# Rescheduling the gathered-row sums, their clean-up and the buffer refills among the one-hot chunks on the vector and scalar engines

A Trainium2 kernel in raw Bass, reviewed for correctness before it was run.

## The reference

~~~python
import numpy as np
import jax
import jax.numpy as jnp
def _softmax(x, axis=-1):
    return jax.nn.softmax(x, axis=axis)
def _gelu(x):
    return jax.nn.gelu(x, approximate=True)
def _silu(x):
    return jax.nn.silu(x)
def _sigmoid(x):
    return jax.nn.sigmoid(x)
def _layernorm(x, axis=-1, eps=1e-05):
    m = jnp.mean(x, axis=axis, keepdims=True)
    v = jnp.var(x, axis=axis, keepdims=True)
    return (x - m) / jnp.sqrt(v + eps)
def _scatter_add(tgt, idx, src, axis=0):
    return tgt.at[idx].add(src)
def _segment_sum(src, seg, n):
    return jax.ops.segment_sum(src, seg, n)
kernel_name = 'mk_rec_standalone_d1_rec_r8_12985b'
def setup_inputs(seed: int=0):
    np.random.seed(seed)
    _w = jnp.asarray
    def _rec_inputs():
        import jax
        import jax.numpy as jnp
        _rk = jax.random.key(seed)
        r_ids = jax.random.randint(jax.random.fold_in(_rk, 1), (512, 32, 20), 0, 12500, jnp.int32)
        r_lengths = jax.random.randint(jax.random.fold_in(_rk, 2), (512, 32), 0, 21, jnp.int32)
        return (r_ids, r_lengths)
    r_ids, r_lengths = _rec_inputs()
    def _L0_rec_setup():
        import jax, jax.numpy as jnp
        import numpy as np
        B, F, V, L, E = (512, 32, 12500, 20, 64)
        key = jax.random.key(seed)
        k1, k2, k3 = jax.random.split(key, 3)
        ids = jax.random.randint(k1, (B, F, L), 0, V, dtype=jnp.int64)
        lengths = jax.random.randint(k2, (B, F), 0, L + 1, dtype=jnp.int64)
        tables = jax.random.normal(k3, (F, V, E), dtype=jnp.float32) * 0.02
        return {'ids': ids, 'lengths': lengths, 'tables': tables}
    _L0_rec_all = _L0_rec_setup()
    _L0_rec_in = {k: v for k, v in _L0_rec_all.items() if k in ('tables',)}
    del _L0_rec_all
    return {'r_ids': r_ids, 'r_lengths': r_lengths, 'L0_rec_tables': _L0_rec_in['tables']}
def reference(r_ids, r_lengths, L0_rec_tables):
    import jax
    import jax.numpy as jnp
    def _L0_rec_ref(ids, lengths, tables):
        import jax, jax.numpy as jnp
        import numpy as np
        B, F, V, L, E = (512, 32, 12500, 20, 64)
        F_, V_, E_ = tables.shape
        Bq, _, L_ = ids.shape
        flat = tables.reshape(F_ * V_, E_)
        offs = jnp.arange(F_, dtype=ids.dtype)[None, :, None] * V_
        emb = flat[ids + offs]
        mask = (jnp.arange(L_) < lengths[..., None]).astype(emb.dtype)
        pooled = jnp.einsum('bfle,bfl->bfe', emb, mask)
        out = pooled.reshape(Bq, F_ * E_)
        return jnp.nan_to_num(out)
    y = _L0_rec_ref(r_ids, r_lengths, L0_rec_tables)
    return y
_drawn_inputs = setup_inputs
def setup_inputs(seed=0):
    import zlib
    import numpy as np
    out = dict(_drawn_inputs(seed))
    spreads = {}
    factors = {}
    for name, (base, spread) in spreads.items():
        noise = np.random.default_rng([zlib.crc32(name.encode()), seed]).standard_normal(out[name].shape)
        drawn = base * np.exp(spread * noise) if base else spread * noise
        out[name] = jnp.asarray(drawn.astype(out[name].dtype))
    for name, factor in factors.items():
        out[name] = (out[name] * factor).astype(out[name].dtype)
    return out
~~~

## The kernel before

This version passed the check below.

~~~python
from contextlib import ExitStack
import concourse.bass as bass
from concourse import mybir
P = 128
M = 15
TRIO = 3
GROUP = 2 * TRIO
SETS = 3
PARTS = 3
CHUNKS = 7
PER_CHUNK = 6
LAG = 3
SLOW = 2
BUFFERS = 4
FIFTH = (0, 2, 1, 3, 4)
UP = (True, True, False, False, True)
BUFFER = (0, 1, 0, 2, 3)
SLOTS = len(BUFFER)
EARLY = 2
NEXT = ((2, 0), (1, 1), (0, 1), (3, 1), (4, 1))
SKIP = 1 << 22
DMA_SCRATCH = 15 * 1024
FMAX = 3.4028234663852886e38
MAGIC = 12582912.0
ALU = mybir.AluOpType
ACT = mybir.ActivationFunctionType
F32 = mybir.dt.float32
F16 = mybir.dt.float16
BF16 = mybir.dt.bfloat16
I32 = mybir.dt.int32
U8 = mybir.dt.uint8
AX_X = mybir.AxisListType.X
def geometry(B, V):
    J = -(-V // P)
    HALF = B // 2
    return J, HALF, 1 + CHUNKS * PER_CHUNK
def build_embedding_bag(nc, ids, lengths, tables, lookup_ids, lookup_lengths, lookup_place, ramps, triangle,
                        out_counted, out_gathered):
    B, F, L = ids.shape
    _, V, E = tables.shape
    J, HALF, GROUPS = geometry(B, V)
    G = F - M
    BLOCKS = B // P
    TILES = BLOCKS * G
    RANKS = TILES * P
    RECORD = L + 1
    WIDE = J * TRIO
    JC = J // CHUNKS
    CE = JC * E
    PADDED = GROUPS * GROUP
    N = M * 2 * GROUPS
    FULL, EXTRA = TILES // SLOTS, TILES % SLOTS
    TAKES = [FULL + (1 if k < EXTRA else 0) for k in range(SLOTS)]
    by_fifth = sorted(range(SLOTS), key=lambda k: FIFTH[k])
    FIRST = [sum(TAKES[m] for m in by_fifth[:FIFTH[k]]) for k in range(SLOTS)]
    COLUMN = [sum(TAKES[:k]) for k in range(SLOTS)]
    assert 0 < EXTRA and EXTRA >= EARLY and M - 2 <= FULL <= M and J % CHUNKS == 0 and PADDED >= HALF
    assert TRIO * L <= 64 and WIDE <= 512 and HALF == 2 * P and 2 * PARTS * E <= 512
    assert (M - 1) * V + J * P <= F * V and F * V + SKIP < 1 << 24
    table_rows = tables.rearrange("f v e -> (f v) e")
    sorted_records = nc.dram_tensor("sorted_records", (RANKS, RECORD), I32, kind="Internal").ap()
    counted_rows = out_counted.rearrange("(m p) n -> p m n", p=P)
    with ExitStack() as ctx:
        def sb(name, shape, dt):
            return ctx.enter_context(nc.sbuf_tensor(name, shape, dt))
        def psum(name, shape, dt):
            return ctx.enter_context(nc.psum_tensor(name, shape, dt))
        def sem(name):
            return ctx.enter_context(nc.semaphore(name))
        counts = [sb(f"counts{h}", [P, J, PADDED], BF16) for h in range(2)]
        table = sb("table", [P, PARTS, J * E], F32)
        onehot_p = sb("onehot_p", [P, PER_CHUNK // 2 + 1, P, 2], BF16)
        onehot_j = sb("onehot_j", [P, PER_CHUNK + 1, WIDE], BF16)
        ramp = sb("ramp", [P, 2 * P + WIDE], F16)
        place = sb("place", [P, 2], F32)
        p_of = sb("p_of", [P, N], U8)
        p_now = sb("p_now", [P, 2, GROUPS], F16)
        j_of = sb("j_of", [P, N], F16)
        pooled = sb("pooled", [P, BLOCKS * E], F32)
        row_now = sb("row_now", [P, BUFFERS, RECORD], I32)
        rows = sb("rows", [P, BUFFERS, L * E], F32)
        summed = sb("summed", [P, SLOTS * E], F32)
        place_summed = sb("place_summed", [P, SLOTS], I32)
        gathered = sb("gathered", [P, SLOTS * E], F32)
        place_now = sb("place_now", [P, SLOTS], I32)
        depth = sb("depth", [P, TILES], I32)
        arrival = sb("arrival", [P, TILES], I32)
        zero = sb("zero", [P, 1], F32)
        is_nan = sb("is_nan", [P, max(BLOCKS, SLOTS) * E], U8)
        rank = summed[:].bitcast(I32)[:, 0:TILES]
        FIRST_COLUMNS = slice(0, 2 * GROUPS)
        OTHER_COLUMNS = slice(2 * GROUPS, N)
        scratch = counts[1][:].rearrange("p a b -> p (a b)").bitcast(I32)
        at = [0]
        def piece(n, dt=I32):
            at[0] += n
            v = scratch[:, at[0] - n:at[0]]
            return v if dt == I32 else v.bitcast(dt)
        look_id, look_len = piece(N), piece(N)
        work_a, work_b = piece(N, F32), piece(N, F32)
        id_tile = piece(TILES * L).rearrange("p (k n) -> p k n", k=BLOCKS)
        len_tile = piece(TILES)
        first_row = piece(G * L).rearrange("p (f l) -> p f l", l=L)
        position = piece(G * L).rearrange("p (f l) -> p f l", l=L)
        masked = piece(G * L).rearrange("p (f l) -> p f l", l=L)
        value = piece(L + 1)
        last_rank = piece(TILES)
        length = piece(TILES, F32)
        has = piece((L + 1) * TILES, F32)
        until = piece((L + 1) * TILES, F32)
        before = piece(L + 1, F32)
        shift = piece(L + 1, F32)
        below = piece(L + 1, F32)
        rank_f, depth_f, arrival_f = piece(TILES, F32), piece(TILES, F32), piece(TILES, F32)
        halves = piece(P + L + 1).bitcast(F16)
        tri, has_sum, before_h = halves[:, 0:2 * P], halves[:, 2 * P:2 * P + L + 1], halves[:, 2 * P + L + 1:2 * (P + L + 1)]
        record_words = rows[:].rearrange("p s n -> p (s n)").bitcast(I32)[:, (BUFFERS * L * E - TILES * RECORD):]
        records = record_words.rearrange("p (t w) -> p t w", w=RECORD)
        pairs = [psum(f"pairs{s}", [P, 2, 512], F32) for s in range(SETS)]
        sums = [psum(f"sums{h}", [P, 512], F32) for h in range(2)]
        ramps_in = sem("ramps_in")
        first_lookups_in = sem("first_lookups_in")
        other_lookups_in = sem("other_lookups_in")
        gather_ids_in = sem("gather_ids_in")
        iotas_done = sem("iotas_done")
        prepared = sem("prepared")
        table_in = [sem(f"table_in{c}") for c in range(CHUNKS)]
        table_landed = sem("table_landed")
        rest_done = sem("rest_done")
        parts_ready = sem("parts_ready")
        table_used = sem("table_used")
        onehots_ready = sem("onehots_ready")
        counted = sem("counted")
        counts_saved = sem("counts_saved")
        sums_done = sem("sums_done")
        sums_read = sem("sums_read")
        p_now_ready = sem("p_now_ready")
        clean_step = sem("clean_step")
        waited = sem("waited")
        pooled_ready = sem("pooled_ready")
        pooled_stored = sem("pooled_stored")
        pooled_free = sem("pooled_free")
        lengths_in = sem("lengths_in")
        length_counts = sem("length_counts")
        ranked = sem("ranked")
        records_ready = sem("records_ready")
        records_out = sem("records_out")
        rows_zeroed = sem("rows_zeroed")
        records_gone = sem("records_gone")
        first_rows_in = sem("first_rows_in")
        depths_ready = sem("depths_ready")
        buffer_zeroed = [sem(f"buffer_zeroed{s}") for s in range(SLOTS)]
        row_now_in = [sem(f"row_now_in{s}") for s in range(SLOTS)]
        gathered_free = sem("gathered_free")
        fill_begun = sem("fill_begun")
        rows_in = [sem(f"rows_in{s}") for s in range(SLOTS)]
        added = sem("added")
        gathered_ready = sem("gathered_ready")
        gathered_stored = sem("gathered_stored")
        def group(f, h, c, i):
            return f * (2 * GROUPS) + c * PER_CHUNK + (h * GROUPS + i + 1)
        def buffer_p(i):
            return (0, 0) if i < 0 else (1 + i // 2, i % 2)
        def pair(h, i):
            return pairs[(h + i + 1) % SETS]
        def tile(b, k):
            return FIRST[k] + b if UP[k] else FIRST[k] + TAKES[k] - 1 - b
        def first_in_buffer(k):
            return BUFFER.index(BUFFER[k]) == k
        def known(n, below):
            return isinstance(n, int) and n < below
        block = ctx.enter_context(nc.Block())
        @block.sync
        def _(sp):
            sp.dma_start(look_id[:, FIRST_COLUMNS], lookup_ids[:, FIRST_COLUMNS]).then_inc(first_lookups_in, 16)
            sp.dma_start(look_len[:, FIRST_COLUMNS], lookup_lengths[:, FIRST_COLUMNS]).then_inc(first_lookups_in, 16)
            sp.dma_start(place[:], lookup_place).then_inc(ramps_in, 16)
            sp.dma_start(ramp[:], ramps).then_inc(ramps_in, 16)
            sp.dma_start(look_id[:, OTHER_COLUMNS], lookup_ids[:, OTHER_COLUMNS]).then_inc(other_lookups_in, 16)
            sp.dma_start(look_len[:, OTHER_COLUMNS], lookup_lengths[:, OTHER_COLUMNS]).then_inc(other_lookups_in, 16)
            sp.sem_inc(pooled_free, 1)
            def load(f, c):
                src = table_rows[bass.ds(f * V, J * P), :].rearrange("(p j) e -> p (j e)", j=J)
                sp.dma_start(table[:, 0, c * CE:(c + 1) * CE], src[:, c * CE:(c + 1) * CE]).then_inc(table_in[c], 16)
            def report(f, c):
                sp.wait_ge(table_in[c], f * 16 + 16)
                sp.sem_inc(table_landed, 1)
            def store(f):
                sp.wait_ge(pooled_ready, f + 1)
                sp.dma_start(counted_rows[:, :, bass.ds(f * E, E)],
                             pooled[:].rearrange("p (m e) -> p m e", e=E)).then_inc(pooled_stored, 16)
                sp.wait_ge(pooled_stored, f * 16 + 16)
                sp.sem_inc(pooled_free, 1)
            for c in range(CHUNKS):
                load(0, c)
            for c in range(CHUNKS):
                report(0, c)
            with sp.Fori(1, M) as f:
                for c in range(CHUNKS):
                    if c < CHUNKS - 1:
                        sp.wait_ge(table_used, (f - 1) * (CHUNKS - 1) + (c + 1))
                    else:
                        sp.wait_ge(sums_done, 2 * f)
                    load(f, c)
                    if c:
                        report(f, c - 1)
                report(f, CHUNKS - 1)
                store(f - 1)
            store(M - 1)
        @block.gpsimd
        def _(pool):
            for out, pattern, base, by in (
                (value, [[1, L + 1]], 0, 0),
                (first_row, [[V, G], [0, L]], M * V, 0),
                (position, [[0, G], [1, L]], 0, 0),
                (records[:, :, L], [[P, TILES]], 0, 1),
            ) + tuple(
                (last_rank[:, COLUMN[k]:COLUMN[k] + TAKES[k]], [[P if UP[k] else -P, TAKES[k]]], tile(0, k) * P + P - 1, 0)
                for k in range(SLOTS)
            ):
                nc.gpsimd.iota(out, pattern=pattern, base=base, channel_multiplier=by).then_inc(iotas_done, 1)
            last_row = pool.to_reg(F * V - 1)
            pool.sem_inc(gathered_free, 1)
            room = BUFFERS * L * E - TILES * RECORD
            all_rows = rows[:].rearrange("p s n -> p (s n)")
            nc.gpsimd.memset(all_rows[:, 0:room], 0.0).then_inc(rows_zeroed, 1)
            pool.wait_ge(records_ready, 1)
            for t in range(TILES):
                nc.gpsimd.indirect_dma_start(
                    out=sorted_records, out_offset=bass.IndirectOffsetOnAxis(ap=rank[:, t:t + 1], axis=0),
                    in_=records[:, t, :], in_offset=None).then_inc(records_out, 16)
            pool.wait_ge(records_out, 16 * TILES)
            for k in range(SLOTS):
                if first_in_buffer(k):
                    nc.gpsimd.dma_start(row_now[:, BUFFER[k], :],
                                        sorted_records[tile(0, k) * P:(tile(0, k) + 1) * P, :]).then_inc(first_rows_in, 16)
            nc.gpsimd.memset(record_words, 0).then_inc(records_gone, 1)
            pool.wait_ge(records_gone, 1)
            pool.wait_ge(rows_zeroed, 1)
            for k in range(SLOTS):
                if first_in_buffer(k):
                    pool.sem_inc(buffer_zeroed[k], 1)
            pool.wait_ge(depths_ready, 1)
            pool.wait_ge(first_rows_in, 16 * BUFFERS)
            def gather(b, k):
                pool.wait_ge(buffer_zeroed[k], b + 1)
                refills = b if first_in_buffer(k) else b + 1
                if not known(refills, 1):
                    pool.wait_ge(row_now_in[k], refills * 16)
                pool.sem_inc(fill_begun, 1)
                n = pool.value_load(depth[0:1, bass.ds(b + COLUMN[k], 1)], min_val=1, max_val=L)
                with ExitStack() as deeper:
                    for l in range(L):
                        if l:
                            deeper.enter_context(pool.If(n > l))
                        nc.gpsimd.indirect_dma_start(
                            out=rows[:, BUFFER[k], l * E:(l + 1) * E], out_offset=None, in_=table_rows,
                            in_offset=bass.IndirectOffsetOnAxis(ap=row_now[:, BUFFER[k], l:l + 1], axis=0),
                            bounds_check=last_row, oob_is_err=False).then_inc(rows_in[k], 16)
            def put(b, slots):
                pool.wait_ge(gathered_ready, b + 1)
                pool.sem_inc(fill_begun, 1)
                for k in range(slots):
                    nc.gpsimd.indirect_dma_start(
                        out=out_gathered, out_offset=bass.IndirectOffsetOnAxis(ap=place_now[:, k:k + 1], axis=0),
                        in_=gathered[:, k * E:(k + 1) * E], in_offset=None).then_inc(gathered_stored, 16)
            def free_gathered(b):
                pool.wait_ge(gathered_stored, (b + 1) * (16 * SLOTS))
                pool.sem_inc(gathered_free, 1)
            def batch(b, slots, first=False):
                for k in range(slots):
                    if k == 2 and not first:
                        put(b - 1, SLOTS)
                    if k == 4 and not first:
                        free_gathered(b - 1)
                    gather(b, k)
                if not first and slots < 3:
                    put(b - 1, SLOTS)
                if not first and slots < SLOTS:
                    free_gathered(b - 1)
            batch(0, SLOTS, first=True)
            with pool.Fori(1, FULL) as b:
                batch(b, SLOTS)
            batch(FULL, EXTRA)
            put(FULL, EXTRA)
            pool.wait_ge(gathered_stored, 16 * TILES)
        @block.scalar
        def _(act):
            act.dma_start(len_tile.rearrange("p (k f) -> p k f", k=BLOCKS),
                          lengths[:, M:F].rearrange("(k p) f -> p k f", p=P)).then_inc(lengths_in, 16)
            act.dma_start(tri, triangle).then_inc(lengths_in, 16)
            act.dma_start(id_tile, ids[:, M:F, :].rearrange("(k p) f l -> p k (f l)", p=P)).then_inc(gather_ids_in, 16)
            def save_counts(f, h, c, i):
                g = PER_CHUNK * c + (i + 1)
                act.wait_ge(counted, group(f, h, c, i) + 1)
                dst = counts[h][:, :, bass.ds(g * GROUP, GROUP)].rearrange("p j (t b) -> p t j b", t=2)
                src = pair(h, i)[:, :, 0:WIDE].rearrange("p t (j b) -> p t j b", b=TRIO)
                nc.scalar.activation(dst, src, ACT.Copy).then_inc(counts_saved, 1)
            def refill(b, k):
                act.wait_ge(added, b * SLOTS + (k + 1))
                n, later = NEXT[k]
                act.dma_start(row_now[:, BUFFER[k], :],
                              sorted_records[bass.ds(tile(b + later, n) * P, P), :]).then_inc(row_now_in[n], 16)
                nc.scalar.activation(rows[:, BUFFER[k], :], zero[:].to_broadcast([P, L * E]),
                                     ACT.Copy).then_inc(buffer_zeroed[n], 1)
            def feature(f):
                for h in range(2):
                    save_counts(f, h, 0, -1)
                    for lo, hi, back, slots in (((0, 1, 2, (1,)), (1, 4, 2, (2,)), (4, CHUNKS, 2, ())),
                                                ((0, 1, 2, (3, 4)), (1, 2, 1, (0,)), (2, CHUNKS, 1, ())))[h]:
                        with act.Fori(lo, hi) as c:
                            for i in range(PER_CHUNK):
                                save_counts(f, h, c, i)
                        for k in slots:
                            if not isinstance(f, int) or refilled(f - back, k):
                                refill(f - back, k)
            def refilled(b, k):
                n, later = NEXT[k]
                return 0 <= b < TAKES[k] and b + later < TAKES[n]
            for f in range(2):
                feature(f)
            with act.Fori(2, FULL) as f:
                feature(f)
            for f in range(FULL, M):
                feature(f)
            for b in range(M - 2, FULL + 1):
                for k in range(SLOTS):
                    if (b > M - 2 or k > 0) and refilled(b, k):
                        refill(b, k)
        @block.tensor
        def _(pe):
            def count(f, h, c, i):
                n = group(f, h, c, i)
                pe.wait_ge(onehots_ready, n + 1)
                free = n - (SETS - 2 if h == 0 and c == 0 and i < 1 else SETS - 1)
                if not known(free, 1):
                    pe.wait_ge(counts_saved, free)
                k, x = buffer_p(i)
                for t in range(2):
                    last = nc.tensor.matmul(pair(h, i)[:, t, 0:WIDE], onehot_p[64 * t:64 * t + 64, k, :, x],
                                            onehot_j[64 * t:64 * t + 64, i + 1, :], start=True, stop=True)
                last.then_inc(counted, 1)
            parts = table[:].bitcast(BF16).rearrange("p t (j e x) -> p t j e x", e=E, x=2)
            def multiply(h, j0, j1):
                for j in range(j0, j1):
                    for k in range(HALF // P):
                        last = nc.tensor.matmul(sums[h][:, k * PARTS * E:(k + 1) * PARTS * E],
                                                counts[h][:, j, k * P:(k + 1) * P], parts[:, :, j, :, 1],
                                                start=(j == 0 and k == 0), stop=(j == J - 1), skip_group_check=True)
                if j1 == J:
                    last.then_inc(sums_done, 1)
                elif h == 1 and j1 % JC == 0:
                    last.then_inc(table_used, 1)
            def phase(f, h, with_counts=True, with_products=True):
                if with_counts:
                    count(f, h, 0, -1)
                if with_products:
                    pe.wait_ge(counts_saved, group(f, h, 0, -1))
                    free = 2 * f + (h - 1)
                    if not known(free, 1):
                        pe.wait_ge(sums_read, free)
                for c in range(CHUNKS):
                    for i in range(PER_CHUNK):
                        if with_counts:
                            count(f, h, c, i)
                        if with_products:
                            if h == 1 and i == 0:
                                pe.wait_ge(parts_ready, f * CHUNKS + (c + 1))
                            multiply(1 - h, c * JC + i * JC // PER_CHUNK, c * JC + (i + 1) * JC // PER_CHUNK)
                    if c == 0 and not with_products:
                        rank_lengths()
            def rank_lengths():
                pe.wait_ge(length_counts, 1)
                nc.tensor.matmul(sums[0][:, 0:L + 1], tri[:, 0:P], has_sum, start=True, stop=False)
                nc.tensor.matmul(sums[0][:, 0:L + 1], tri[:, P:2 * P], before_h, start=False, stop=True)
                nc.tensor.matmul(sums[1][:, 0:L + 1], tri[:, P:2 * P], before_h, start=True, stop=True).then_inc(ranked, 1)
            phase(0, 0, with_products=False)
            phase(0, 1)
            with pe.Fori(1, M) as f:
                for h in range(2):
                    phase(f, h)
            phase(M, 0, with_counts=False)
        @block.vector
        def _(dve):
            done = [0]
            def step(ins):
                done[0] += 1
                ins.then_inc(prepared, 1)
                dve.wait_ge(prepared, done[0])
            def rows_of_block(k):
                idx = records[:, k * G:(k + 1) * G, 0:L]
                lens = len_tile[:, k * G:(k + 1) * G].unsqueeze(2).to_broadcast([P, G, L])
                nc.vector.tensor_tensor(masked, position, lens, ALU.is_ge)
                step(nc.vector.tensor_tensor(idx, id_tile[:, k, :].rearrange("p (f l) -> p f l", l=L), first_row, ALU.add))
                step(nc.vector.scalar_tensor_tensor(out=idx, in0=masked, scalar=float(SKIP), in1=idx,
                                                    op0=ALU.mult, op1=ALU.add))
            def by_value(x):
                return x.rearrange("p (v t) -> p v t", t=TILES)
            def over_tiles(x):
                return x.unsqueeze(2).to_broadcast([P, L + 1, TILES])
            def count_lengths():
                step(nc.vector.tensor_scalar(length, len_tile, 0.0, float(L), ALU.max, ALU.min))
                step(nc.vector.tensor_tensor(by_value(has), length.unsqueeze(1).to_broadcast([P, L + 1, TILES]),
                                             over_tiles(value), ALU.is_equal))
                step(nc.vector.tensor_tensor_scan(until, has, has, 0.0, ALU.add, ALU.max))
                ends = by_value(until)[:, :, TILES - 1]
                nc.vector.memset(before[:, 0:1], 0.0)
                step(nc.vector.tensor_copy(before[:, 1:L + 1], ends[:, 0:L]))
                nc.vector.tensor_copy(before_h, before)
                nc.vector.tensor_tensor(has_sum, ends, before, ALU.subtract).then_inc(length_counts, 1)
            def rank_bags():
                dve.wait_ge(ranked, 1)
                step(nc.vector.scalar_tensor_tensor(out=shift, in0=sums[0][:, 0:L + 1], scalar=-1.0, in1=before,
                                                    op0=ALU.add, op1=ALU.subtract))
                nc.vector.tensor_copy(below, sums[1][:, 0:L + 1])
                step(nc.vector.tensor_tensor(by_value(until), by_value(until), over_tiles(shift), ALU.add))
                step(nc.vector.tensor_tensor(until, until, has, ALU.mult))
                step(nc.vector.tensor_reduce(out=rank_f, in_=until.rearrange("p (v t) -> p t v", t=TILES),
                                             axis=AX_X, op=ALU.add))
                nc.vector.tensor_copy(rank, rank_f).then_inc(records_ready, 1)
            def find_depths():
                fits = has[:, 0:TILES * L].rearrange("p (t l) -> p t l", l=L)
                step(nc.vector.tensor_tensor(fits, below[:, 1:L + 1].unsqueeze(1).to_broadcast([P, TILES, L]),
                                             last_rank.unsqueeze(2).to_broadcast([P, TILES, L]), ALU.is_le))
                step(nc.vector.tensor_reduce(out=depth_f, in_=fits, axis=AX_X, op=ALU.add))
                step(nc.vector.tensor_scalar(depth_f, depth_f, 1.0, None, ALU.max))
                for k in range(SLOTS):
                    mine = slice(COLUMN[k], COLUMN[k] + TAKES[k])
                    nc.vector.tensor_tensor_scan(arrival_f[:, mine], depth_f[:, mine], depth_f[:, mine], 0.0, ALU.add, ALU.max)
                step(nc.vector.tensor_copy(depth[:], depth_f))
                step(nc.vector.tensor_scalar(arrival[:], arrival_f, 16.0, None, ALU.mult))
                dve.sem_inc(depths_ready, 1)
            def columns_of_lookups(part):
                a, b = work_a[:, part], work_b[:, part]
                step(nc.vector.tensor_scalar(a, look_id[:, part], 1.0 / J, 0.5 / J - 0.5, ALU.mult, ALU.add))
                step(nc.vector.tensor_scalar(b, a, MAGIC, MAGIC, ALU.add, ALU.subtract))
                nc.vector.tensor_copy(p_of[:, part], b)
                step(nc.vector.scalar_tensor_tensor(out=a, in0=b, scalar=-float(J), in1=look_id[:, part],
                                                    op0=ALU.mult, op1=ALU.add))
                step(nc.vector.tensor_scalar(b, a, float(TRIO), place[:, 1:2], ALU.mult, ALU.add))
                step(nc.vector.scalar_tensor_tensor(out=j_of[:, part], in0=look_len[:, part], scalar=place[:, 0:1], in1=b,
                                                    op0=ALU.is_gt, op1=ALU.mult))
            def between(c):
                if c == 0:
                    dve.wait_ge(iotas_done, 4 + SLOTS)
                    dve.wait_ge(lengths_in, 32)
                    count_lengths()
                elif c <= 2:
                    if c == 1:
                        dve.wait_ge(gather_ids_in, 16)
                    for k in range((c - 1) * BLOCKS // 2, c * BLOCKS // 2):
                        rows_of_block(k)
                elif c == 3:
                    rank_bags()
                elif c == 5:
                    dve.wait_ge(other_lookups_in, 32)
                    columns_of_lookups(OTHER_COLUMNS)
                elif c == 6:
                    find_depths()
            ramp_twice = ramp[:, 0:2 * P].rearrange("p (n x) -> p n x", x=2)
            def onehots(f, h, c, i):
                n = group(f, h, c, i)
                free = n - (PER_CHUNK - 2) if i % 2 == 0 else n - (PER_CHUNK - 1)
                if not known(free, 1):
                    dve.wait_ge(counted, free)
                k, x = buffer_p(i)
                if i < 0:
                    nc.vector.tensor_scalar(onehot_p[:, k, :, x], ramp_twice[:, :, 0], p_of[:, bass.ds(n, 1)], None,
                                            ALU.is_equal)
                elif x == 0:
                    mine = p_now[:, h, bass.ds(c * PER_CHUNK + (i + 1), 2)]
                    nc.vector.tensor_tensor(onehot_p[:, k, :, :], ramp_twice,
                                            mine.unsqueeze(1).to_broadcast([P, P, 2]), ALU.is_equal)
                nc.vector.tensor_scalar(onehot_j[:, i + 1, :], ramp[:, 2 * P:], j_of[:, bass.ds(n, 1)], None,
                                        ALU.is_equal).then_inc(onehots_ready, 1)
            def start_half(f, h):
                nc.vector.tensor_copy(p_now[:, h, :], p_of[:, bass.ds(group(f, h, 0, -1), GROUPS)]).then_inc(p_now_ready, 1)
                onehots(f, h, 0, -1)
                dve.wait_ge(p_now_ready, 2 * f + (h + 1))
                dve.sem_inc(waited, 1)
            def upper_halves(t):
                return table[:, t, :].bitcast(BF16).rearrange("p (n x) -> p n x", x=2)[:, :, 1]
            def cut_rest(f, c, part, parts, k):
                sl = bass.ds(c * CE + part * CE // parts, CE // parts)
                if part == 0:
                    dve.wait_ge(table_landed, f * CHUNKS + c + 1)
                nc.vector.tensor_tensor(table[:, 1, sl], table[:, 0, sl], upper_halves(0)[:, sl],
                                        ALU.subtract).then_inc(rest_done, 1)
            def cut_low(f, c, part, parts, k):
                sl = bass.ds(c * CE + part * CE // parts, CE // parts)
                dve.wait_ge(rest_done, f * (CHUNKS + SLOW) + k + 1)
                cut = nc.vector.tensor_tensor(table[:, 2, sl], table[:, 1, sl], upper_halves(1)[:, sl], ALU.subtract)
                if part == parts - 1:
                    cut.then_inc(parts_ready, 1)
            def nan_to_num(y, x, k):
                w = x.shape[1]
                nc.vector.tensor_tensor(is_nan[:, 0:w], x, x, ALU.not_equal).then_inc(clean_step, 1)
                nc.vector.tensor_scalar(y, x, FMAX, -FMAX, ALU.min, ALU.max).then_inc(clean_step, 1)
                dve.wait_ge(clean_step, k * 2 + 2)
                dve.sem_inc(waited, 1)
                return nc.vector.copy_predicated(y, is_nan[:, 0:w], zero[:].to_broadcast([P, w]))
            def read_sums(f, h):
                dve.wait_ge(sums_done, 2 * f + (h + 1))
                if h == 0:
                    dve.wait_ge(pooled_free, f + 1)
                nc.vector.tensor_reduce(
                    out=pooled[:, 2 * h * E:2 * (h + 1) * E].rearrange("p (k e) -> p k e", e=E),
                    in_=sums[h][:, 0:2 * PARTS * E].rearrange("p (k t e) -> p k e t", t=PARTS, e=E),
                    axis=AX_X, op=ALU.add).then_inc(sums_read, 1)
            def clean_pooled(f, uses):
                dve.wait_ge(sums_read, 2 * f + 3)
                nan_to_num(pooled[:], pooled[:], uses).then_inc(pooled_ready, 1)
            def add_rows(b, k):
                rows_then = dve.value_load(arrival[0:1, bass.ds(b + COLUMN[k], 1)], min_val=16, max_val=16 * L * (FULL + 1))
                dve.wait_ge(rows_in[k], rows_then)
                nc.vector.tensor_reduce(out=summed[:, k * E:(k + 1) * E],
                                        in_=rows[:, BUFFER[k], :].rearrange("p (l e) -> p e l", e=E),
                                        axis=AX_X, op=ALU.add)
                nc.vector.tensor_copy(place_summed[:, k:k + 1], row_now[:, BUFFER[k], L:L + 1]).then_inc(added, 1)
            def clean_gathered(b, slots, uses):
                dve.wait_ge(added, b * SLOTS + slots)
                dve.wait_ge(gathered_free, b + 1)
                nc.vector.tensor_copy(place_now[:, 0:slots], place_summed[:, 0:slots])
                nan_to_num(gathered[:, 0:slots * E], summed[:, 0:slots * E], uses).then_inc(gathered_ready, 1)
            def chunk(f, h, c, *cut):
                for i in range(PER_CHUNK):
                    onehots(f, h, c, i)
                    if cut and i == 1:
                        cut_rest(f, *cut)
                    if cut and i == 4:
                        cut_low(f, *cut)
            def feature(f):
                start_half(f, 0)
                with dve.Fori(0, LAG) as c:
                    chunk(f, 0, c)
                read_sums(f - 1, 0)
                if not known(f, 2):
                    add_rows(f - 2, 2)
                with dve.Fori(0, SLOW) as c:
                    chunk(f, 0, c * 2 + LAG, c, 0, 2, c * 2)
                    chunk(f, 0, c * 2 + (LAG + 1), c, 1, 2, c * 2 + 1)
                if not known(f, 2):
                    for k in range(3, SLOTS):
                        add_rows(f - 2, k)
                    clean_gathered(f - 2, SLOTS, uses_before(f))
                second_half(f)
            def second_half(f):
                start_half(f, 1)
                chunk(f, 1, 0, SLOW, 0, 1, 2 * SLOW)
                if not known(f, 1):
                    add_rows(f - 1, 0)
                with dve.Fori(1, CHUNKS - SLOW) as c:
                    chunk(f, 1, c, c + SLOW, 0, 1, c + 2 * SLOW)
                if not known(f, 1):
                    read_sums(f - 1, 1)
                with dve.Fori(CHUNKS - SLOW, CHUNKS) as c:
                    chunk(f, 1, c)
                if not known(f, 1):
                    clean_pooled(f - 1, 0 if known(f, 2) else uses_before(f) + 1)
                    add_rows(f - 1, 1)
            def uses_before(f):
                return 2 * f - 3
            def first_half_of_all():
                start_half(0, 0)
                for c in range(CHUNKS):
                    if c < LAG:
                        chunk(0, 0, c)
                    else:
                        k = c - LAG
                        chunk(0, 0, c, k // 2, k % 2, 2, k)
                    between(c)
            nc.vector.memset(zero[:], 0.0)
            dve.sem_inc(sums_read, 1)
            dve.wait_ge(ramps_in, 32)
            dve.wait_ge(first_lookups_in, 32)
            columns_of_lookups(FIRST_COLUMNS)
            first_half_of_all()
            second_half(0)
            feature(1)
            with dve.Fori(2, M) as f:
                feature(f)
            uses = uses_before(M)
            for b in range(M - 2, FULL + 1):
                slots = SLOTS if b < FULL else EXTRA
                for k in range(EARLY if b == M - 2 else 0, slots):
                    add_rows(b, k)
                clean_gathered(b, slots, uses)
                uses += 1
            for h in range(2):
                read_sums(M - 1, h)
            clean_pooled(M - 1, uses)
def kernel(r_ids, r_lengths, L0_rec_tables):
    import numpy as np
    import concourse.bacc as bacc
    from concourse.bass_utils import run_bass_kernel_spmd
    ids, lengths, tables = (np.ascontiguousarray(a) for a in (r_ids, r_lengths, L0_rec_tables))
    B, F, L = ids.shape
    _, V, E = tables.shape
    J, HALF, GROUPS = geometry(B, V)
    TILES = B // P * (F - M)
    def by_group(a):
        padded = np.zeros((2, GROUPS * GROUP, M, L), a.dtype)
        padded[:, :HALF] = a.reshape(2, HALF, M, L)
        there = np.zeros((2, 64, M, 2, GROUPS), a.dtype)
        there[:, :TRIO * L] = padded.reshape(2, GROUPS, 2, TRIO, M, L).transpose(2, 3, 5, 4, 0, 1).reshape(
            2, TRIO * L, M, 2, GROUPS)
        return there.reshape(P, M * 2 * GROUPS)
    place = np.zeros((2, 64, 2), np.float32)
    place[:, :, 0] = 1 << 20
    place[:, :TRIO * L, 0] = np.arange(TRIO * L) % L
    place[:, :TRIO * L, 1] = 1 + np.arange(TRIO * L) // L
    ramps = np.concatenate([np.arange(2 * P) // 2, 1 + np.arange(J * TRIO)]).astype(np.float16)
    arrays = {
        "ids": ids,
        "lengths": lengths,
        "tables": tables,
        "lookup_ids": by_group(ids[:, :M]),
        "lookup_lengths": by_group(np.broadcast_to(lengths[:, :M, None], (B, M, L))),
        "lookup_place": place.reshape(P, 2),
        "ramps": np.tile(ramps, (P, 1)),
        "triangle": np.concatenate([np.triu(np.ones((P, P)), 1), np.ones((P, P))], axis=1).astype(np.float16),
    }
    nc = bacc.Bacc("TRN2", target_bir_lowering=False, num_devices=1, dynamic_dma_scratch_size=DMA_SCRATCH)
    args = [nc.dram_tensor(n, a.shape, mybir.dt.from_np(a.dtype), kind="ExternalInput").ap()
            for n, a in arrays.items()]
    args.append(nc.dram_tensor("out_counted", (B, M * E), F32, kind="ExternalOutput").ap())
    args.append(nc.dram_tensor("out_gathered", (TILES * P, E), F32, kind="ExternalOutput").ap())
    build_embedding_bag(nc, *args)
    got = run_bass_kernel_spmd(nc, [arrays], core_ids=[0]).results[0]
    tiles = got["out_gathered"].reshape(B // P, F - M, P, E).transpose(0, 2, 1, 3).reshape(B, (F - M) * E)
    return np.concatenate([got["out_counted"], tiles], axis=1)
~~~

## The change

The gathered features are summed one slot at a time between the counting chunks, and this version spreads those sums more evenly over a feature. Slot 1 moves from the end of a feature to just after the first chunk of the next one, slots 3 and 4 are separated, and the clean-up of a batch moves next to the last chunks of the second half. The scalar engine's refills move to match, each placed about one chunk after the sum that frees its buffer. `EARLY` becomes 1, because only slot 0 of the last batch is now summed inside the feature loop.

~~~diff
--- before.py
+++ after.py
@@ -15,9 +15,9 @@
 FIFTH = (0, 2, 1, 3, 4)
 UP = (True, True, False, False, True)
 BUFFER = (0, 1, 0, 2, 3)
 SLOTS = len(BUFFER)
-EARLY = 2
+EARLY = 1
 NEXT = ((2, 0), (1, 1), (0, 1), (3, 1), (4, 1))
 SKIP = 1 << 22
 DMA_SCRATCH = 15 * 1024
 FMAX = 3.4028234663852886e38
@@ -305,10 +305,10 @@
                                      ACT.Copy).then_inc(buffer_zeroed[n], 1)
             def feature(f):
                 for h in range(2):
                     save_counts(f, h, 0, -1)
-                    for lo, hi, back, slots in (((0, 1, 2, (1,)), (1, 4, 2, (2,)), (4, CHUNKS, 2, ())),
-                                                ((0, 1, 2, (3, 4)), (1, 2, 1, (0,)), (2, CHUNKS, 1, ())))[h]:
+                    for lo, hi, back, slots in (((0, 2, 2, (1,)), (2, 4, 2, (2,)), (4, CHUNKS, 2, ())),
+                                                ((0, 1, 2, (3,)), (1, 6, 2, (4,)), (6, CHUNKS, 1, (0,))))[h]:
                         with act.Fori(lo, hi) as c:
                             for i in range(PER_CHUNK):
                                 save_counts(f, h, c, i)
                         for k in slots:
@@ -529,36 +529,41 @@
                         cut_rest(f, *cut)
                     if cut and i == 4:
                         cut_low(f, *cut)
             def feature(f):
+                served = not known(f, 2)
                 start_half(f, 0)
-                with dve.Fori(0, LAG) as c:
+                chunk(f, 0, 0)
+                if served:
+                    add_rows(f - 2, 1)
+                with dve.Fori(1, LAG) as c:
                     chunk(f, 0, c)
                 read_sums(f - 1, 0)
-                if not known(f, 2):
+                if served:
                     add_rows(f - 2, 2)
                 with dve.Fori(0, SLOW) as c:
                     chunk(f, 0, c * 2 + LAG, c, 0, 2, c * 2)
                     chunk(f, 0, c * 2 + (LAG + 1), c, 1, 2, c * 2 + 1)
-                if not known(f, 2):
-                    for k in range(3, SLOTS):
-                        add_rows(f - 2, k)
-                    clean_gathered(f - 2, SLOTS, uses_before(f))
+                if served:
+                    add_rows(f - 2, 3)
                 second_half(f)
             def second_half(f):
+                served = not known(f, 2)
                 start_half(f, 1)
-                chunk(f, 1, 0, SLOW, 0, 1, 2 * SLOW)
+                with dve.Fori(0, CHUNKS - SLOW) as c:
+                    chunk(f, 1, c, c + SLOW, 0, 1, c + 2 * SLOW)
+                if served:
+                    add_rows(f - 2, 4)
+                if not known(f, 1):
+                    read_sums(f - 1, 1)
+                chunk(f, 1, CHUNKS - 2)
+                if served:
+                    clean_gathered(f - 2, SLOTS, uses_before(f))
                 if not known(f, 1):
                     add_rows(f - 1, 0)
-                with dve.Fori(1, CHUNKS - SLOW) as c:
-                    chunk(f, 1, c, c + SLOW, 0, 1, c + 2 * SLOW)
+                chunk(f, 1, CHUNKS - 1)
                 if not known(f, 1):
-                    read_sums(f - 1, 1)
-                with dve.Fori(CHUNKS - SLOW, CHUNKS) as c:
-                    chunk(f, 1, c)
-                if not known(f, 1):
-                    clean_pooled(f - 1, 0 if known(f, 2) else uses_before(f) + 1)
-                    add_rows(f - 1, 1)
+                    clean_pooled(f - 1, uses_before(f) + 1 if served else 0)
             def uses_before(f):
                 return 2 * f - 3
             def first_half_of_all():
                 start_half(0, 0)
~~~

## The check

The check is the build for the chip, then a run in the instruction-level simulator with its race detector on. The run must end, and the outputs must be finite and agree with the reference within bounds. The ways it can end:

A. it passes
B. a data race: two accesses to the same memory (SBUF, PSUM or DRAM) that nothing orders, a PSUM bank conflict among them
C. a semaphore race: a wait that different increments can meet, or an increment or clear that is not ordered with a wait and can change what the wait sees
D. deadlock or hang: instructions wait on each other for ever, whether the build finds the cycle, the simulator stops, or the run times out
E. NaN or inf turns up in an output or on the way
F. wrong values: finite, but they differ from the reference by more than the check allows
G. a read of memory that was never written or still holds another tile's data, or an access out of bounds
H. the build refuses the kernel: no space, an operand or instruction that the hardware rules do not allow, or a check of the builder such as low-precision accumulation
I. the chip stops the program with an error

## The review, before the run

Sizes: TILES = 68, FULL = 13, EXTRA = 3, TAKES = (14, 14, 14, 13, 13), CHUNKS = 7, LAG = 3, SLOW = 2.

**Order of the sums on Vector.**
- `second_half(1)` does (0,0).
- Feature f ≥ 2 does (f-2,1) after h0 chunk 0, (f-2,2) after chunk 2 and (f-2,3) after chunk 6. In h1 it does (f-2,4) after chunk 4 and (f-1,0) after chunk 5.
- Feature 14 ends with (13,0), and the tail starts at `EARLY` = 1 with (13,1) and (13,2).
- Each (b,k) occurs once, in order b*5+k. The total is 65 + 3 = 68, which is what `clean_gathered(13, 3)` waits for. Every `added` threshold therefore names the right sum.

**Refills on Scalar against sums.** These are the deadlock risk, since Scalar also saves the counts that Vector's one-hots need.
- `refill(f-2,1)` follows h0 chunk 1, with its sum after chunk 0.
- `refill(f-2,2)` follows chunk 3, with its sum after chunk 2.
- `refill(f-2,3)` follows h1 chunk 0, with its sum at the end of h0.
- `refill(f-2,4)` follows chunk 5, with its sum after chunk 4.
- `refill(f-1,0)` follows chunk 6, with its sum after chunk 5.
- Saving those chunks already requires Vector to have passed the sum, so Scalar never holds Vector back in a cycle.

**Sums against gathers.**
- Sum (b,0), in feature b+1 h1, needs `refill(b-1,2)`, from h0 of that feature.
- Sum (b,2), in feature b+2, needs `refill(b,0)`, the last act of feature b+1. Its counts need only one-hots and parts that are already issued.
- Slots 1, 3 and 4 need refills a whole feature old.
- Buffer 0 therefore still alternates between slots 0 and 2.

**GpSimd chain.** `put(b-1)` comes before `gather(b,2)` and needs `clean_gathered(b-1)`, in feature b+1 h1. Sum (b,2) is in feature b+2. `free_gathered(b-1)` comes before `gather(b,4)`, so sum (b,4) implies that the `gathered_free` wait can be met. No cycle appears.

**Ends of the loops.** On Scalar, f = 1 gives only (0,0). f = 13 gives b = 11 for slots 1 to 4 and (12,0). f = 14 gives (12,1), (12,2) and (13,0). The trailing loop adds nothing. These match the tiles that GpSimd gathers.

**`clean_step`.** The uses are 0 in feature 1, then 2f-3 and 2f-2 up to 25 and 26, then 27 and 28. `clean_gathered` still precedes `clean_pooled`, and the conditional parses as `(uses_before(f) + 1) if served else 0`.

**`summed` and `place_summed`.** This place deserves the least trust: `add_rows(f - 1, 0)` now directly follows `clean_gathered(f - 2, ...)` and overwrites slot 0. Both reads of `summed` carry `clean_step`, and `dve.wait_ge(clean_step, k * 2 + 2)` runs before `copy_predicated`. The copy to `place_now` is earlier in the same in-order queue. The read after write is guarded by `dve.wait_ge(added, b * SLOTS + slots)`, which the Trainium skill's VectorE page makes necessary even on one engine. `is_nan` is rewritten only after a later chunk.

**PSUM.** `read_sums(f-1,1)` still sits between chunks 4 and 5. PE is then accumulating into `sums[0]`, in another bank. It cannot reopen `sums[1]` before `sums_read` reaches 2f+1, the count after this read. `read_sums(f-1,0)` keeps its place, and `sums_read` reaches 31 for the last `clean_pooled`.

**One-hots and table cuts.** Chunks 0 to 6 are each emitted once per half: 1 + 2 + 4 in h0 and 5 + 1 + 1 in h1. The cut indices remain 0–3 and 4–8, nine per feature, and all seven parts are still cut by h1 chunk 4.

**Build.** Static chunk numbers with a register f were already used. There are still five `value_load` calls per trip. No tensor, shape, dtype or semaphore changes, so numerics and initialisation are as before. The start-up overlay in `counts[1]` is still finished before `second_half(0)`.

Chances: A 91%, B 2%, C 1%, D 3%, E 0.5%, F 1%, G 0.5%, H 0.7%, I 0.3%.

Forecast: A

## The result

The version failed with a data race.

~~~text
RaceCondition: Single-core race (core 0)
WRITE(is_nan) without proper synchronization with prior op READ(is_nan) which is DVE instruction #510, but this WRITE is only synchronized with DVE instructions through #509.
Prior Instruction I-7178 : DVE CopyPredicated out=[dt.float32@gathered_set:[[320, 128], [1, 320]]] in=[dt.uint8@is_nan_set:[[320, 128], [1, 320]], dt.float32@zero_set:[[1, 128], [0, 320]]]  update:S[gathered_ready]++1
Current Instruction I-7249 : DVE TensorTensor wait:S[sums_read]>=R[DVE_tmp_7246] out=[dt.uint8@is_nan_set:[[320, 128], [1, 256]]] in=[dt.float32@pooled_set:[[256, 128], [1, 256]], dt.float32@pooled_set:[[256, 128], [1, 256]]] op=AluOpType.not_equal  update:S[clean_step]++1
~~~

## The repair

A later version passed the same check. Against the failing version:

~~~diff
--- before.py
+++ after.py
@@ -562,6 +562,8 @@
                     add_rows(f - 1, 0)
                 chunk(f, 1, CHUNKS - 1)
                 if not known(f, 1):
+                    if served:
+                        dve.wait_ge(gathered_ready, f - 1)
                     clean_pooled(f - 1, uses_before(f) + 1 if served else 0)
             def uses_before(f):
                 return 2 * f - 3
~~~

## Why

**The lines.** `nan_to_num` keeps one mask buffer, `is_nan`, for two callers. `clean_gathered` ends in `copy_predicated`, which reads `is_nan` and increments only `gathered_ready`. `clean_pooled` waits on `sums_read` and then runs `nc.vector.tensor_tensor(is_nan[:, 0:w], x, x, ALU.not_equal)`, which overwrites it. The tool's two instructions fit these. The first has 320 columns (five slots of E = 64) and `update:S[gathered_ready]++1`. The second has 256 columns (BLOCKS * E) and a wait on `sums_read` against a register, so it is inside the feature loop.

**Before the change.** `clean_gathered(f - 2, ...)` ran at the end of the first half, before `second_half(f)`. Vector then waited on instructions of its own that came after the mask read. One was `dve.wait_ge(p_now_ready, 2 * f + (h + 1))` in `start_half(f, 1)`. Another was the `rest_done` wait in each `cut_low` of that half, met by the `cut_rest` before it. A third was the `sums_read` wait in `clean_pooled`, met by the later `read_sums(f - 1, 1)`. Completion of any of these covers the earlier `copy_predicated`.

**After the change.** Vector's order in the second half is `start_half(f, 1)`, chunks 0 to 4, `add_rows(f - 2, 4)`, `read_sums(f - 1, 1)`, chunk 5, `clean_gathered(f - 2, ...)`, `add_rows(f - 1, 0)`, chunk 6, `clean_pooled(f - 1, ...)`. All these covering instructions now come before the mask read. None of the waits left between it and the mask write reaches the read:

- `sums_read`: `clean_pooled(f - 1)` waits for 2(f-1) + 3 = 2f + 1. With the initial `sem_inc`, that value is the increment of `read_sums(f - 1, 1)`, before the read.
- `rows_in[0]` in `add_rows(f - 1, 0)`: in GpSimd's code, `gather(f-1, 0)` precedes `put(f-2)`, the place that waits for this `gathered_ready`.
- `counted` in chunk 6: GROUPS = 43, so its groups are 86f+80 to 86f+85. The highest threshold, at i = 4 and i = 5, is 86f+80. It proves that PE counted group 86f+79, and hence that Vector finished that group's one-hot. That group is the last of chunk 5, issued before `clean_gathered`.
- `added` is incremented by `add_rows(f - 1, 0)`, but Vector waits on it only at the next `clean_gathered`.

The last proof Vector holds is `dve.wait_ge(clean_step, k * 2 + 2)` inside `nan_to_num`, just ahead of `copy_predicated`. That agrees with "synchronized with DVE instructions through #509" when the reader is #510.

**The repair.** `dve.wait_ge(gathered_ready, f - 1)` stands directly before `clean_pooled`. `clean_gathered(b)` makes increment b + 1, so b = f - 2 makes increment f - 1. The wait is met exactly when the `copy_predicated` of this feature completes. Only Vector increments `gathered_ready`, and the holder stands earlier in Vector's own code, so no cycle arises. `if served:` restricts the wait to features that ran a clean-up. Both added lines belong to the cure, which is a real ordering of read before write, and the version with them passed.

The tail needed nothing. `clean_gathered(13, ...)` is followed by both `read_sums(M - 1, h)`, and the last `clean_pooled` waits for their increments.

The message does not say on which trip it fired, nor whether #509 is the `tensor_scalar` or the `sem_inc(waited, 1)` after it. Moving `clean_gathered` ahead of `read_sums(f - 1, 1)`, or using two mask buffers, should also cure it (not run).

## On a chip

Harm on a chip looks unlikely: by the code, eleven Vector operations (two in `add_rows`, nine in chunk 6) lie between the mask read and the overwrite. The Trainium skill's TensorE page ("TensorE: Matmul & The Clock Gate") gives Vector a strictly in-order queue, and its VectorE page ("VectorE: DVE Perf Modes") describes a stale same-engine read-after-write that one intervening operation removes. Neither measures a write after read, so this is an inference and nothing shown settles it.

## The review in hindsight

The review closed the faulty place with "`is_nan` is rewritten only after a later chunk." It assumed that a chunk in between orders Vector against itself, without working out the chunk's thresholds. `free = n - (PER_CHUNK - 2)` and `n - (PER_CHUNK - 1)` in `onehots` look back four or five groups. The waits of a single chunk therefore reach only the last group of the chunk before, issued ahead of `clean_gathered`.

The review also noted that `read_sums(f-1,1)` "still sits between chunks 4 and 5", but did not say that `clean_gathered` had moved from before it to after it. Asking which instruction makes `sums_read` reach 2f+1, and whether it follows the `copy_predicated`, would have shown the wait to be too early.

The hunt went to `summed` and `place_summed`, where the `clean_step` argument is sound. The same question about `is_nan`, whose reader increments only `gathered_ready`, finds no wait for that semaphore on Vector at all. The tracing of sums, refills and gathers met no contradiction in the run.

## What to carry to other kernels

When an instruction is moved within one engine's stream, list the waits that used to follow it and ask for each whether the increment that meets it still comes after the moved instruction. A scratch buffer shared by two calls of a helper needs this check from the last read in one call to the first write in the next, even on the same engine. For a wait that reaches back through another engine, compute which of the engine's own instructions the threshold proves finished; a look-back of several groups can stop just short.
